# A change to a kernel

A Trainium2 kernel in raw Bass. Each change is traced through the code before it is run; then its result is given, and at the end why.

## The inputs

The reference program's inputs, by name, type and shape:

~~~text
x: float32 [2, 1024, 256]
ctx_1024: float32 [2, 77, 256]
L0_xattn_w_q: float32 [256, 256]
L0_xattn_w_k: float32 [256, 256]
L0_xattn_w_v: float32 [256, 256]
L0_xattn_w_o: float32 [256, 256]
L0_ffn_gate_w: float32 [8, 256]
L0_ffn_w1: float32 [8, 256, 256]
L0_ffn_w2: float32 [8, 256, 256]
L0_ffn_w3: float32 [8, 256, 256]
L0_ffn_sw1: float32 [256, 256]
L0_ffn_sw2: float32 [256, 256]
L0_ffn_sw3: float32 [256, 256]
L0_ffn_expert_bias: float32 [8]
~~~

## The kernel

This version passes the check below. Parts that the changes do not touch are left out, as marked.

~~~python
import numpy as np
import concourse.bass as bass
from concourse import mybir
F32 = mybir.dt.float32
F32R = mybir.dt.float32r
BF16 = mybir.dt.bfloat16
I32 = mybir.dt.int32
U32 = mybir.dt.uint32
ALU = mybir.AluOpType
ACT = mybir.ActivationFunctionType
AXX = mybir.AxisListType.X
P = 128
BATCH, SEQ, DIM = 2, 1024, 256
KEYS, HEADS = 77, 16
HD = DIM // HEADS
TOKENS = BATCH * SEQ
TILES = TOKENS // P
TILES_PER_BATCH = SEQ // P
KT = DIM // P
EXPERTS, TOPK = 8, 2
EPS = 1e-5
BANK = 512
HEADS_PER_BANK = 4
BANK_COLS = HEADS_PER_BANK * KEYS
HALF_COLS = HEADS * KEYS // 2
CHUNKS = -(-HEADS * KEYS // P)
PCOLS = CHUNKS * P
VHEADS = 3
VN = CHUNKS * VHEADS
HV = HD + 1
UP = 2 * DIM
EW = KT * UP + KT * DIM
REGION = TOKENS + P
ROW = DIM + 3
ID_EVEN, SCORE, ID_ODD = DIM, DIM + 1, DIM + 2
RESULTS = TOPK * TOKENS
TILES_B = TOPK * TOKENS // P + EXPERTS - 1
SPLIT_STEPS = 12
SPLIT = EXPERTS * EW // SPLIT_STEPS
SUM_BUFS = 4
LIST_BUFS = 4
FIRST, LAST = -2, TILES + 3
ROUTE_LINKS, ROUTE_SCORES = 10, 8
TABLE_COUNTS, TABLE_TILES = 2, 15
def head_base(c):
    return min(P * c // KEYS, HEADS - VHEADS)
def need(eng, semaphore, value):
    if not isinstance(value, int) or value > 0:
        eng.wait_ge(semaphore, value)
def live(known, shift):
    return known is None or 0 <= known + shift < TILES
def splitting(known):
    return known is None or 2 <= known < 2 + SPLIT_STEPS
def run_phase_a(eng, step):
    for i in range(FIRST, 4):
        step(i, i % 2, i, 0)
    for batch, (lo, hi) in enumerate(((4, TILES_PER_BATCH), (TILES_PER_BATCH, TILES - 2))):
        with eng.Fori(lo // 2, hi // 2) as turn:
            for par in range(2):
                step(turn * 2 + par, par, None, batch)
    for i in range(TILES - 2, LAST):
        step(i, i % 2, i, 1)
def run_phase_b(eng, step):
    for j in range(LIST_BUFS):
        step(j, j, j)
    with eng.Fori(1, (TILES_B - 3) // LIST_BUFS) as turn:
        for buf in range(LIST_BUFS):
            step(turn * LIST_BUFS + buf, buf, None)
    for j in range(TILES_B - 3, TILES_B):
        step(j, j % LIST_BUFS, j)
def cols(n, width=DIM):
    return bass.ds(n * width, width)
def v3(t, a):
    return t.rearrange("p (a b) -> p a b", a=a)
def layer_kernel(nc, x, ctxt, wqt, wkt, wvt, wot, gatet, bias, wffn, out):
    def sb(name, n, dt=F32):
        return nc.alloc_sbuf_tensor(name, [P, n], dt)
    lists = nc.dram_tensor("lists", [EXPERTS * REGION + P, ROW], F32, kind="Internal").ap()
    value_rows = nc.dram_tensor("value_rows", [BATCH, HEADS * KEYS, HD], F32, kind="Internal").ap()
    results = nc.dram_tensor("results", [RESULTS + 2 * P, DIM], F32, kind="Internal").ap()
    resid = sb("resid", TILES * DIM)
    wq, wk, wv, wo = (sb(n, KT * DIM) for n in ("wq", "wk", "wv", "wo"))
    gate_raw = sb("gate_raw", KT * EXPERTS)
    gate_hi = sb("gate_hi", KT * EXPERTS, F32R)
    gate_lo = sb("gate_lo", KT * EXPERTS, F32R)
    bias_b = sb("bias_b", EXPERTS)
    ctx_t = sb("ctx_t", KT * BATCH * KEYS)
    w_stage = sb("w_stage", 2 * SPLIT)
    w_hi = sb("w_hi", (EXPERTS + 1) * EW, F32R)
    w_lo = sb("w_lo", (EXPERTS + 1) * EW, F32R)
# ... lines 91 to 99 left out
    upper = sb("upper", P, BF16)
    ones = sb("ones", P, BF16)
    minus_half = sb("minus_half", 1)
    iota_e = sb("iota_e", EXPERTS)
# ... lines 104 to 106 left out
    pad_rows = sb("pad_rows", ROW)
# ... lines 108 to 117 left out
    xn2 = sb("xn2", 2 * (DIM + 1))
    x2_hi, x2_lo = sb("x2_hi", 2 * DIM, F32R), sb("x2_lo", 2 * DIM, F32R)
    act_s, silu_s, hid = sb("act_s", DIM), sb("silu_s", DIM), sb("hid", 2 * DIM)
    h_hi, h_lo = sb("h_hi", DIM, F32R), sb("h_lo", DIM, F32R)
    th8, score, ranked, top8 = (sb(n, EXPERTS) for n in ("th8", "score", "ranked", "top8"))
    top8_i = sb("top8_i", EXPERTS, U32)
    chosen_f = sb("chosen_f", TOPK)
    picked = sb("picked", TOPK * EXPERTS)
    mask_bf, mask_sum = sb("mask_bf", EXPERTS, BF16), sb("mask_sum", EXPERTS, BF16)
    onehot, picked_r = sb("onehot", 2 * TOPK * EXPERTS), sb("picked_r", TOPK * EXPERTS)
    scores2, ranks2 = sb("scores2", TILES * TOPK), sb("ranks2", TOPK)
    dest_f, dest = sb("dest_f", TOPK), sb("dest", 2 * TOPK, I32)
# ... lines 130 to 132 left out
    v_rows = row_space[:, BATCH * DIM:BATCH * DIM + BATCH * CHUNKS * HD]
    counts, counts_i = sb("counts", EXPERTS), sb("counts_i", EXPERTS, I32)
    over = sb("over", EXPERTS * TILES)
    n_tiles, end_tile, start_tile = (sb(n, EXPERTS) for n in ("n_tiles", "end_tile", "start_tile"))
    passed, passed_n = sb("passed", TILES_B * EXPERTS), sb("passed_n", TILES_B * EXPERTS)
    expert_f, before_f, row_f = (sb(n, TILES_B) for n in ("expert_f", "before_f", "row_f"))
    column_i, row_i = sb("column_i", TILES_B, I32), sb("row_i", TILES_B, I32)
    y_rows = sb("y_rows", 2 * DIM)
    meta = sb("meta", 2 * TILES_B)
    psum = nc.alloc_psum_tensor("psum", [P, 8 * BANK], F32)
    bank = [psum[:, n * BANK:(n + 1) * BANK] for n in range(8)]
    o_b, q_b, t_b, h_b = bank[4:8]
    hidden_b = (h_b, bank[0])
    score_view = (psum[:, 0:4 * BANK].rearrange("p (g c) -> p g c", g=4)[:, :, 0:BANK_COLS]
                  .rearrange("p g (h k) -> p g h k", k=KEYS))
    s = {name: nc.alloc_semaphore(name) for name in (
        "x0_in x_in ctx_in wk_in wq_in wv_in wo_in gate_in bias_in shared_in split_in0 split_in1 "
        "filled masked pads_done k_ps k_out k_low k_masked v_ps v_out v_stored v_in0 v_in1 v_done gate_high gate_low "
        "shared_hi shared_lo split_hi split_lo "
        "ln1_step pow1 xn1 t1_ps t1_out q_ps q_high q_low s_ps maxed subbed exped pt_ps pt_out "
        "pv_ps inv_done normed ot_ps ot_out o_ps x1_done ln2_step pow2 xn2_done "
        "t2_ps x2_high x2_low h_ps tanh_h silu_done hid_done gate_ps tanh_g route_step scaled_done "
        "rank_ps rank_read scat0 scat1 ht_ps h_high h_low y_ps acc_done count_ps table_step dest_step pad_out "
        "b_in0 b_in1 b_in2 b_in3 b_t_ps b_x_high b_x_low b_h_ps b_silu b_hid b_ht_ps b_h_high b_h_low b_y_ps "
        "b_y b_meta b_out0 b_out1 c_in0 c_in1 c_in2 c_in3 c_first c_sum c_out").split()}
    split_in, scat = [s["split_in0"], s["split_in1"]], [s["scat0"], s["scat1"]]
    b_in, b_out = [s[f"b_in{n}"] for n in range(LIST_BUFS)], [s["b_out0"], s["b_out1"]]
    c_in = [s[f"c_in{n}"] for n in range(SUM_BUFS)]
    with nc.Block() as block:
        @block.sync
        def _(sp):
            x_tiles = x.rearrange("(t p) d -> p t d", p=P)
            resid_tiles = resid[:, :].rearrange("p (t d) -> p t d", d=DIM)
            sp.dma_start(wk[:, :], wkt).then_inc(s["wk_in"], 16)
            sp.dma_start(resid_tiles[:, 0:2, :], x_tiles[:, 0:2, :]).then_inc(s["x0_in"], 16)
            sp.dma_start(wv[:, :], wvt).then_inc(s["wv_in"], 16)
            sp.dma_start(wo[:, :], wot).then_inc(s["wo_in"], 16)
            for a in (2, 9):
                sp.dma_start(resid_tiles[:, a:a + 7, :], x_tiles[:, a:a + 7, :]).then_inc(s["x_in"], 16)
            sp.dma_start(w_stage[:, 0:EW], wffn[:, EXPERTS * EW:(EXPERTS + 1) * EW]).then_inc(s["shared_in"], 16)
            sp.wait_ge(s["v_stored"], 16)
            sp.wait_ge(s["filled"], 14)
            full, rest = divmod(HEADS * KEYS, P)
            for b in range(BATCH):
                to = v3(v_rows[:, cols(b, CHUNKS * HD)], CHUNKS)
                sp.dma_start(to[:, 0:full, :], value_rows[b, 0:full * P, :]
                             .rearrange("(c p) d -> p c d", p=P)).then_inc(s[f"v_in{b}"], 16)
                sp.dma_start(to[0:rest, full, :], value_rows[b, full * P:, :]).then_inc(s[f"v_in{b}"], 16)
            sp.wait_ge(s["shared_lo"], 1)
            for n in range(2):
                sp.dma_start(w_stage[:, n * SPLIT:(n + 1) * SPLIT],
                             wffn[:, n * SPLIT:(n + 1) * SPLIT]).then_inc(split_in[n], 16)
            with sp.Fori(0, SPLIT_STEPS // 2 - 1) as turn:
                for par in range(2):
                    sp.wait_ge(s["split_lo"], turn * 2 + par + 1)
                    sp.dma_start(w_stage[:, cols(par, SPLIT)],
                                 wffn[:, cols(turn * 2 + par + 2, SPLIT)]).then_inc(split_in[par], 16)
            sp.wait_ge(s["table_step"], TABLE_COUNTS)
            sp.wait_ge(s["pads_done"], 5)
            for e in range(EXPERTS):
                n_rows = sp.value_load(counts_i[0:1, e:e + 1], min_val=0, max_val=TOKENS)
                sp.dma_start(lists[bass.ds(n_rows + e * REGION, P), :], pad_rows[:, :]).then_inc(s["pad_out"], 16)
            sp.dma_start(lists[EXPERTS * REGION:, :], pad_rows[:, :]).then_inc(s["pad_out"], 16)
            sp.wait_ge(s["pad_out"], 16 * (EXPERTS + 1))
            for par in range(2):
                sp.wait_ge(scat[par], 16 * TOPK * (TILES // 2))
            sp.wait_ge(s["table_step"], TABLE_TILES)
            def load(j, buf, known):
                row = sp.value_load(row_i[0:1, bass.ds(j, 1)], min_val=0, max_val=EXPERTS * REGION)
                need(sp, s["b_t_ps"], j - LIST_BUFS + 1)
                need(sp, s["b_meta"], j - LIST_BUFS + 1)
                sp.dma_start(list_rows[:, cols(buf, ROW)], lists[bass.ds(row, P), :]).then_inc(b_in[buf], 16)
# ... lines 205 to 216 left out
        def _(pool):
# ... lines 218 to 228 left out
            def cut(t, op, fill, base, pattern, per_partition):
                pool.affine_select(out=t, in_=t, compare_op=op, fill=fill, base=base, pattern=[pattern],
                                   channel_multiplier=per_partition).then_inc(s["masked"], 1)
# ... lines 232 to 254 left out
            def scatter(par):
                for k in range(TOPK):
                    n = par * TOPK + k
                    pool.indirect_dma_start(
                        lists, bass.IndirectOffsetOnAxis(ap=dest[:, n:n + 1], axis=0),
                        scaled[:, cols(n, ROW)], None).then_inc(scat[par], 16)
            def step(i, par, known, _):
                if live(known, -1):
                    pool.wait_ge(s["ln2_step"], 3 * i)
                    pool.tensor_tensor(rstd2[:, :], ve2[:, :], minus_half[:, :], ALU.pow).then_inc(s["pow2"], 1)
                if live(known, -3):
                    pool.wait_ge(s["scaled_done"], 3 * TOPK * (i - 2))
                    pool.wait_ge(s["dest_step"], 3 * (i - 2))
                if live(known, 2):
                    pool.wait_ge(s["ln1_step"], 3 * (i + 3))
                    pool.tensor_tensor(rstd1[:, :], ve1[:, :], minus_half[:, :], ALU.pow).then_inc(s["pow1"], 1)
                if live(known, -3):
                    scatter(1 - par)
                if known == -1:
                    pool.wait_ge(s["shared_hi"], 1)
                    pool.tensor_tensor(w_lo[:, cols(EXPERTS, EW)], w_stage[:, 0:EW],
                                       w_hi[:, cols(EXPERTS, EW)].bitcast(F32),
                                       ALU.subtract).then_inc(s["shared_lo"], 1)
                if splitting(known):
                    pool.wait_ge(s["split_hi"], i - 1)
                    pool.tensor_tensor(w_lo[:, cols(i - 2, SPLIT)], w_stage[:, cols(par, SPLIT)],
                                       w_hi[:, cols(i - 2, SPLIT)].bitcast(F32),
                                       ALU.subtract).then_inc(s["split_lo"], 1)
                if live(known, -2):
                    if known == 2:
                        pool.wait_ge(s["pads_done"], 6)
                    pool.wait_ge(s["route_step"], (i - 2) * ROUTE_LINKS + ROUTE_SCORES)
                    need(pool, scat[par], (i - 2 - par) * 8 * TOPK)
                    for k in range(TOPK):
                        n = par * TOPK + k
                        a = n * ROW
                        score_k = scores2[:, cols((i - 2) * TOPK + k, 1)]
                        xs = xn2[:, cols(par, DIM + 1)]
                        pool.tensor_tensor(scaled[:, a:a + DIM], xs[:, 0:DIM],
                                           score_k.to_broadcast([P, DIM]), ALU.mult).then_inc(s["scaled_done"], 1)
                        pool.tensor_tensor(scaled[:, a + SCORE:a + SCORE + 1], xs[:, DIM:DIM + 1],
                                           score_k, ALU.mult).then_inc(s["scaled_done"], 1)
                        id_k = ids[:, cols((i - 2) * TOPK + k, 1)]
                        pool.tensor_copy(scaled[:, a + ID_EVEN:a + ID_ODD + 1:2].bitcast(I32),
                                         id_k.to_broadcast([P, 2])).then_inc(s["scaled_done"], 1)
            run_phase_a(pool, step)
            for j in range(TILES_B):
                par = j % 2
                pool.wait_ge(s["b_y"], j + 1)
                index = meta[:, 2 * j + par:2 * j + par + 1].bitcast(I32)
# ... lines 305 to 308 left out
        def _(act):
# ... lines 310 to 324 left out
            def exponentials(i, g):
                act.wait_ge(s["subbed"], 2 * i + g + 1)
                part = probs[:, cols(g, HALF_COLS)]
                act.activation(part, part, ACT.Exp, scale=float(HD) ** -0.5).then_inc(s["exped"], 1)
            def step(i, par, known, _):
                if live(known, -1):
                    act.wait_ge(s["ot_ps"], i)
                    act.activation(attn_t[:, :], q_b[:, 0:DIM], ACT.Copy).then_inc(s["ot_out"], 1)
                if live(known, 1):
                    act.wait_ge(s["t1_ps"], i + 2)
                    act.activation(xn_t[:, :], q_b[:, 0:DIM], ACT.Copy).then_inc(s["t1_out"], 1)
                if live(known, -2):
                    act.wait_ge(s["t2_ps"], i - 1)
                    act.activation(x2_hi[:, 0:DIM], t_b[:, 0:DIM], ACT.Copy).then_inc(s["x2_high"], 1)
                if live(known, 1):
                    act.wait_ge(s["q_ps"], i + 2)
                    act.activation(q_hi[:, :], q_b[:, 0:DIM], ACT.Copy).then_inc(s["q_high"], 1)
                if live(known, 0):
                    exponentials(i, 0)
                if live(known, -2):
                    act.wait_ge(s["h_ps"], i - 1)
                    need(act, s["silu_done"], i - 2)
                    act.activation(act_s[:, :], h_b[:, 0:DIM], ACT.Tanh, scale=0.5).then_inc(s["tanh_h"], 1)
                if live(known, 0):
                    exponentials(i, 1)
                if live(known, -2):
                    act.wait_ge(s["gate_ps"], i - 1)
                    act.activation(th8[:, :], t_b[:, 0:EXPERTS], ACT.Tanh, scale=0.5).then_inc(s["tanh_g"], 1)
                if live(known, 0):
                    for g in range(3):
                        act.wait_ge(s["pt_ps"], 3 * i + g + 1)
                        n = min(BANK, PCOLS - BANK * g)
                        act.activation(probs_t[:, BANK * g:BANK * g + n], bank[g][:, 0:n],
                                       ACT.Copy).then_inc(s["pt_out"], 1)
                if live(known, -2):
                    act.wait_ge(s["ht_ps"], i - 1)
                    act.activation(h_hi[:, :], t_b[:, 0:DIM], ACT.Copy).then_inc(s["h_high"], 1)
                if splitting(known):
                    act.wait_ge(split_in[par], (i - par) * 8)
                    act.activation(w_hi[:, cols(i - 2, SPLIT)], w_stage[:, cols(par, SPLIT)],
                                   ACT.Copy).then_inc(s["split_hi"], 1)
                if known == -1:
                    act.wait_ge(s["shared_in"], 16)
                    act.activation(w_hi[:, cols(EXPERTS, EW)], w_stage[:, 0:EW], ACT.Copy).then_inc(s["shared_hi"], 1)
            run_phase_a(act, step)
            def x_high(j, par):
                act.wait_ge(s["b_t_ps"], j + 1)
                act.activation(x2_hi[:, cols(par)], q_b[:, 0:DIM], ACT.Copy).then_inc(s["b_x_high"], 1)
            def silu(j, par):
                act.wait_ge(s["b_h_ps"], j + 1)
                need(act, s["b_hid"], j)
                act.activation(act_s[:, :], hidden_b[par][:, 0:DIM], ACT.Silu).then_inc(s["b_silu"], 1)
# ... lines 377 to 400 left out
        def _(dve):
            tt, stt, ts = dve.tensor_tensor, dve.scalar_tensor_tensor, dve.tensor_scalar
            def chain(semaphore, before):
                count = [0]
                def link(ins, until=True):
                    count[0] += 1
                    ins.then_inc(semaphore, 1)
                    if until:
                        dve.wait_ge(semaphore, before + count[0])
                return link
            def values(b):
                dve.wait_ge(s[f"v_in{b}"], 32)
                view = v3(vals[:, cols(b, VN * HV)], VN)
                rows = v3(v_rows[:, cols(b, CHUNKS * HD)], CHUNKS)
                for h in range(VHEADS):
                    tt(view[:, h::VHEADS, 0:HD], rows, val_mask[:, h::VHEADS].unsqueeze(2)
                       .to_broadcast([P, CHUNKS, HD]), ALU.mult).then_inc(s["v_done"], 1)
                dve.tensor_copy(view[:, :, HD:HV], val_mask[:, :].unsqueeze(2)).then_inc(s["v_done"], 1)
            def keys(b):
                for half in range(2):
                    for raw, part in ((k_raw_hi, k_hi), (k_raw_lo, k_lo)):
                        tt(v3(part[:, cols(b * 2 + half, BANK_COLS)], HEADS_PER_BANK),
                           raw[:, cols(half * BATCH + b, KEYS)].bitcast(F32).unsqueeze(1)
                           .to_broadcast([P, HEADS_PER_BANK, KEYS]),
                           head_mask[:, :].unsqueeze(2).to_broadcast([P, HEADS_PER_BANK, KEYS]),
                           ALU.mult).then_inc(s["k_masked"], 1)
            def less_max(g):
                tt(probs[:, cols(g, HALF_COLS)].rearrange("p (b h k) -> p b h k", b=2, k=KEYS),
                   score_view[:, 2 * g:2 * g + 2, :, :],
                   v3(row_max[:, cols(g, HEADS // 2)], 2).unsqueeze(3)
                   .to_broadcast([P, 2, HEADS_PER_BANK, KEYS]), ALU.subtract).then_inc(s["subbed"], 1)
            def step(i, par, known, _):
# ... lines 433 to 474 left out
                if live(known, -2):
                    dve.wait_ge(s["silu_done"], i - 1)
                    stt(hid[:, 0:DIM], silu_s[:, :], 0.5, h_b[:, DIM:2 * DIM], ALU.mult, ALU.mult).then_inc(s["hid_done"], 1)
                if live(known, 2):
                    if known == FIRST:
                        dve.wait_ge(s["x0_in"], 16)
                    if known == 0:
                        dve.wait_ge(s["x_in"], 32)
                    x0 = resid[:, cols(i + 2)]
                    norms.append((s["ln1_step"], (i + 2) * 3, stats1, mv1, ve1))
                    dve.bn_stats(stats1[:, :], x0).then_inc(s["ln1_step"], 1)
# ... lines 486 to 519 left out
                if live(known, -2):
                    dve.wait_ge(s["route_step"], (i - 2) * ROUTE_LINKS + 4)
                    link(dve.tensor_copy(chosen_f[:, :], top8_i[:, 0:TOPK]))
                    link(tt(v3(hot, TOPK), iota_e[:, :].unsqueeze(1).to_broadcast([P, TOPK, EXPERTS]),
                            chosen_f[:, :].unsqueeze(2).to_broadcast([P, TOPK, EXPERTS]), ALU.is_equal), until=False)
                if live(known, 0):
                    dve.wait_ge(s["pv_ps"], i + 1)
                    o_heads = v3(o_b[:, 0:HEADS * HV], HEADS)
                    dve.reciprocal(row_inv[:, :].unsqueeze(2), o_heads[:, :, HD:HV]).then_inc(s["inv_done"], 1)
                if live(known, -2):
                    dve.wait_ge(s["route_step"], (i - 2) * ROUTE_LINKS + 6)
                    link(tt(v3(picked[:, :], TOPK), v3(hot, TOPK),
                            score[:, :].unsqueeze(1).to_broadcast([P, TOPK, EXPERTS]), ALU.mult), until=False)
# ... lines 533 to 548 left out
                if known == FIRST:
# ... lines 550 to 553 left out
                    keys(0)
                    dve.wait_ge(s["gate_high"], 1)
                    tt(gate_lo[:, :], gate_raw[:, :], gate_hi[:, :].bitcast(F32), ALU.subtract).then_inc(s["gate_low"], 1)
                    dve.wait_ge(s["bias_in"], 16)
                    dve.wait_ge(s["filled"], 14)
                if known == -1:
                    dve.wait_ge(s["masked"], 5 + 2 * CHUNKS)
                    values(0)
                if known == 0:
                    keys(1)
                    values(1)
            run_phase_a(dve, step)
            link = chain(s["table_step"], 0)
            dve.wait_ge(s["count_ps"], 1)
            link(dve.tensor_copy(counts[:, :], t_b[:, 0:EXPERTS]))
            link(dve.tensor_copy(counts_i[:, :], counts[:, :]))
            link(tt(v3(over[:, :], EXPERTS), counts[:, :].unsqueeze(2).to_broadcast([P, EXPERTS, TILES]),
                    iota_m[:, :].unsqueeze(1).to_broadcast([P, EXPERTS, TILES]), ALU.is_gt))
            link(dve.tensor_reduce(n_tiles[:, :], v3(over[:, :], EXPERTS), axis=AXX, op=ALU.add))
            link(dve.tensor_tensor_scan(end_tile[:, :], ones_e[:, :], n_tiles[:, :], 0.0, ALU.mult, ALU.add))
            link(tt(start_tile[:, :], end_tile[:, :], n_tiles[:, :], ALU.subtract))
            link(tt(v3(passed[:, :], TILES_B), iota_j[:, :].unsqueeze(2).to_broadcast([P, TILES_B, EXPERTS]),
                    end_tile[:, :].unsqueeze(1).to_broadcast([P, TILES_B, EXPERTS]), ALU.is_ge))
            link(dve.tensor_reduce(expert_f[:, :], v3(passed[:, :], TILES_B), axis=AXX, op=ALU.add))
            link(tt(v3(passed_n[:, :], TILES_B), v3(passed[:, :], TILES_B),
                    n_tiles[:, :].unsqueeze(1).to_broadcast([P, TILES_B, EXPERTS]), ALU.mult))
            link(dve.tensor_reduce(before_f[:, :], v3(passed_n[:, :], TILES_B), axis=AXX, op=ALU.add))
            link(tt(row_f[:, :], iota_j[:, :], before_f[:, :], ALU.subtract))
            link(ts(before_f[:, :], expert_f[:, :], float(REGION), None, ALU.mult))
            link(stt(row_f[:, :], row_f[:, :], float(P), before_f[:, :], ALU.mult, ALU.add))
            link(ts(row_i[:, :], row_f[:, :], float(EXPERTS * REGION), None, ALU.min))
            link(ts(column_i[:, :], expert_f[:, :], float(EXPERTS - 1), float(EW), ALU.min, ALU.mult))
            def x_low(j, par):
                dve.wait_ge(s["b_x_high"], j + 1)
                tt(x2_lo[:, cols(par)], q_b[:, 0:DIM], x2_hi[:, cols(par)].bitcast(F32),
                   ALU.subtract).then_inc(s["b_x_low"], 1)
            def keep_meta(j, buf):
                dve.wait_ge(s["b_t_ps"], j + 1)
                a = buf * ROW + (ID_EVEN, SCORE)[buf % 2]
                dve.tensor_copy(meta[:, cols(j, 2)].bitcast(I32),
                                list_rows[:, a:a + 2].bitcast(I32)).then_inc(s["b_meta"], 1)
            def hidden(j, par):
                dve.wait_ge(s["b_silu"], j + 1)
                need(dve, s["b_ht_ps"], j - 1)
                tt(hid[:, cols(par)], act_s[:, :], hidden_b[par][:, DIM:2 * DIM], ALU.mult).then_inc(s["b_hid"], 1)
            def step_b(j, buf, known):
                par = buf % 2
                dve.wait_ge(s["b_h_high"], j + 1)
                tt(h_lo[:, :], t_b[:, 0:DIM], h_hi[:, :].bitcast(F32), ALU.subtract).then_inc(s["b_h_low"], 1)
                if known is None or known + 3 < TILES_B:
                    x_low(j + 3, 1 - par)
                    keep_meta(j + 3, (buf + 3) % LIST_BUFS)
                if known is None or known + 2 < TILES_B:
                    hidden(j + 2, par)
# ... lines 608 to 622 left out
        def _(pe):
            mm = pe.matmul
            def product(to, stationary, moving, start=True, stop=True):
                (ah, al), (bh, bl) = stationary, moving
                mm(to, ah, bl, start=start, stop=False)
                mm(to, al, bh, start=False, stop=False)
                return mm(to, ah, bh, start=False, stop=stop)
            def transposed(to, rows):
                for kt in range(KT):
                    last = pe.transpose(to[:, cols(kt, P)], rows[:, cols(kt, P)], ident[:, :])
                return last
# ... lines 634 to 641 left out
            def values():
                pe.wait_ge(s["wv_in"], 16)
                for b in range(BATCH):
                    for kt in range(KT):
                        last = mm(bank[0][0:KEYS, cols(b)], ctx_t[:, cols(kt * BATCH + b, KEYS)],
                                  wv[:, cols(kt)], start=kt == 0, stop=kt == KT - 1)
                last.then_inc(s["v_ps"], 1)
            def scores(half, batch):
                for r in range(2):
                    rows = slice(64 * r, 64 * r + 64)
                    q = [t[rows, cols(half, P)] for t in (q_hi, q_lo)]
                    k = [t[rows, cols(batch * 2 + half, BANK_COLS)] for t in (k_hi, k_lo)]
                    last = product(bank[2 * half + r][:, 0:BANK_COLS], q, k)
                return last
            def step(i, par, known, batch):
                if live(known, 0):
                    if known == 0:
                        pe.wait_ge(s["k_masked"], 4)
                        pe.wait_ge(s["v_out"], 1)
                    if known is None and batch == 1:
                        pe.wait_ge(s["k_masked"], 8)
# ... lines 663 to 667 left out
                    transposed(q_b, attn).then_inc(s["ot_ps"], 1)
                if live(known, -3):
                    pe.wait_ge(s["route_step"], (i - 2) * ROUTE_LINKS)
                    mm(t_b[:, 0:EXPERTS], upper[:, :], mask_bf[:, :], start=True, stop=False)
                    mm(t_b[:, 0:EXPERTS], ones[:, :], mask_sum[:, :], start=False, stop=True).then_inc(s["rank_ps"], 1)
                if live(known, 0):
                    scores(1, batch).then_inc(s["s_ps"], 1)
                if live(known, 1):
                    if known == -1:
                        pe.wait_ge(s["masked"], 1)
                    pe.wait_ge(s["xn1"], i + 2)
                    need(pe, s["ot_out"], i)
# ... lines 680 to 701 left out
                if live(known, -2):
                    if known == 2:
                        pe.wait_ge(s["shared_lo"], 1)
                        pe.wait_ge(s["gate_low"], 1)
                    pe.wait_ge(s["x2_low"], i - 1)
                    need(pe, s["acc_done"], i - 2)
                    for kt in range(KT):
                        w = EXPERTS * EW + kt * UP
                        last = product(h_b, [t[:, cols(kt, P)] for t in (x2_hi, x2_lo)],
                                       [t[:, w:w + UP] for t in (w_hi, w_lo)],
                                       start=kt == 0, stop=kt == KT - 1)
                    last.then_inc(s["h_ps"], 1)
                    for kt in range(KT):
                        last = product(t_b[:, 0:EXPERTS], [t[:, cols(kt, P)] for t in (x2_hi, x2_lo)],
                                       [t[:, cols(kt, EXPERTS)] for t in (gate_hi, gate_lo)],
                                       start=kt == 0, stop=kt == KT - 1)
                    last.then_inc(s["gate_ps"], 1)
                if live(known, 0):
                    if known == 0:
                        pe.wait_ge(s["filled"], 14)
                    for c in range(CHUNKS):
                        if c in (0, 4):
# ... lines 724 to 731 left out
                if live(known, 0):
# ... lines 733 to 737 left out
                    for c in range(CHUNKS):
                        if c % 4 == 0:
                            pe.wait_ge(s["pt_out"], 3 * i + c // 4 + 1)
                        last = mm(o_b[:, head_base(c) * HV:(head_base(c) + VHEADS) * HV],
                                  probs_t[:, cols(c, P)], vals[:, cols(batch * CHUNKS + c, VHEADS * HV)],
                                  start=c == 0, stop=c == CHUNKS - 1, skip_group_check=True)
                    last.then_inc(s["pv_ps"], 1)
                if live(known, -2):
                    pe.wait_ge(s["h_low"], i - 1)
                    for kt in range(KT):
                        w = EXPERTS * EW + KT * UP + kt * DIM
                        last = product(h_b[:, 0:DIM], [t[:, cols(kt, P)] for t in (h_hi, h_lo)],
                                       [t[:, w:w + DIM] for t in (w_hi, w_lo)],
                                       start=kt == 0, stop=kt == KT - 1)
                    last.then_inc(s["y_ps"], 1)
            values()
            run_phase_a(pe, step)
            pe.wait_ge(s["rank_read"], TILES)
            mm(t_b[:, 0:EXPERTS], ones[:, :], mask_sum[:, :], start=True, stop=False)
            mm(t_b[:, 0:EXPERTS], ones[:, :], mask_bf[:, :], start=False, stop=True).then_inc(s["count_ps"], 1)
            pe.wait_ge(s["split_lo"], SPLIT_STEPS)
            pe.wait_ge(s["table_step"], TABLE_TILES)
            def rows_transposed(j):
                need(pe, s["b_x_low"], j)
                pe.wait_ge(b_in[j % LIST_BUFS], 16 * (j // LIST_BUFS + 1))
                transposed(q_b, list_rows[:, cols(j % LIST_BUFS, ROW)]).then_inc(s["b_t_ps"], 1)
            def first_column(j):
                return pe.value_load(column_i[0:1, j:j + 1], min_val=0, max_val=(EXPERTS - 1) * EW)
            def gate_up(j, column):
                par = j % 2
                for kt in range(KT):
                    last = product(hidden_b[par], [t[:, par * DIM + kt * P:par * DIM + (kt + 1) * P] for t in (x2_hi, x2_lo)],
                                   [t[:, bass.ds(column + kt * UP, UP)] for t in (w_hi, w_lo)],
                                   start=kt == 0, stop=kt == KT - 1)
                last.then_inc(s["b_h_ps"], 1)
# ... lines 773 to 795 left out
_OUT = ((BATCH, SEQ, DIM), "float32")
def _partition_first(w_t):
    n = w_t.shape[-1]
    return np.ascontiguousarray(w_t.reshape(KT, P, n).transpose(1, 0, 2).reshape(P, KT * n))
def kernel(**inputs):
# ... lines 801 to 805 left out
    def expert(w1, w3, w2):
        up = _partition_first(np.concatenate([w1.T, w3.T], axis=1))
        return np.concatenate([up, _partition_first(w2.T)], axis=1)
# ... lines 809 to 822 left out
    args = [nc.dram_tensor(n, v.shape, mybir.dt.from_np(v.dtype), kind="ExternalInput").ap()
            for n, v in arrays.items()]
    out = nc.dram_tensor("out_x", (TOKENS, DIM), mybir.dt.from_np(np.dtype(_OUT[1])), kind="ExternalOutput").ap()
# ... lines 826 to 829 left out
~~~

## The check

Each version is built for the chip and then run in the instruction-level simulator with its race detector on. The run must end, and the outputs must be finite and agree with the reference within bounds. A version can fail by a data race, a semaphore race, a deadlock, NaN or inf, wrong values, a read of memory that it has not written, or a refusal by the build. The simulator fills memory that was never written with NaN and refuses most reads of bytes that still belong to an earlier tile.

## Change 1, to the kernel above

~~~diff
--- before.py
+++ after.py
@@ -30,7 +30,7 @@
 HV = HD + 1
 UP = 2 * DIM
 EW = KT * UP + KT * DIM
-REGION = TOKENS + P
+REGION = TOKENS + 2 * P
 ROW = DIM + 3
 ID_EVEN, SCORE, ID_ODD = DIM, DIM + 1, DIM + 2
 RESULTS = TOPK * TOKENS
@@ -39,9 +39,10 @@
 SPLIT = EXPERTS * EW // SPLIT_STEPS
 SUM_BUFS = 4
 LIST_BUFS = 4
-FIRST, LAST = -2, TILES + 3
+FIRST, LAST = -2, TILES + 1
 ROUTE_LINKS, ROUTE_SCORES = 10, 8
-TABLE_COUNTS, TABLE_TILES = 2, 15
+LAST_ROUTE_MASK = 8
+TABLE_TILES = 13
 def head_base(c):
     return min(P * c // KEYS, HEADS - VHEADS)
 def need(eng, semaphore, value):
@@ -133,7 +134,7 @@
     v_rows = row_space[:, BATCH * DIM:BATCH * DIM + BATCH * CHUNKS * HD]
     counts, counts_i = sb("counts", EXPERTS), sb("counts_i", EXPERTS, I32)
     over = sb("over", EXPERTS * TILES)
-    n_tiles, end_tile, start_tile = (sb(n, EXPERTS) for n in ("n_tiles", "end_tile", "start_tile"))
+    n_tiles, end_tile = sb("n_tiles", EXPERTS), sb("end_tile", EXPERTS)
     passed, passed_n = sb("passed", TILES_B * EXPERTS), sb("passed_n", TILES_B * EXPERTS)
     expert_f, before_f, row_f = (sb(n, TILES_B) for n in ("expert_f", "before_f", "row_f"))
     column_i, row_i = sb("column_i", TILES_B, I32), sb("row_i", TILES_B, I32)
@@ -146,13 +147,13 @@
     score_view = (psum[:, 0:4 * BANK].rearrange("p (g c) -> p g c", g=4)[:, :, 0:BANK_COLS]
                   .rearrange("p g (h k) -> p g h k", k=KEYS))
     s = {name: nc.alloc_semaphore(name) for name in (
-        "x0_in x_in ctx_in wk_in wq_in wv_in wo_in gate_in bias_in shared_in split_in0 split_in1 "
-        "filled masked pads_done k_ps k_out k_low k_masked v_ps v_out v_stored v_in0 v_in1 v_done gate_high gate_low "
+        "x0_in x1_in x2_in ctx_in wk_in wq_in wv_in wo_in gate_in bias_in shared_in split_in0 split_in1 "
+        "early_counts filled masked pads_done k_ps k_out k_low k_masked v_ps v_out v_stored v_in0 v_in1 v_done gate_high gate_low "
         "shared_hi shared_lo split_hi split_lo "
         "ln1_step pow1 xn1 t1_ps t1_out q_ps q_high q_low s_ps maxed subbed exped pt_ps pt_out "
         "pv_ps inv_done normed ot_ps ot_out o_ps x1_done ln2_step pow2 xn2_done "
         "t2_ps x2_high x2_low h_ps tanh_h silu_done hid_done gate_ps tanh_g route_step scaled_done "
-        "rank_ps rank_read scat0 scat1 ht_ps h_high h_low y_ps acc_done count_ps table_step dest_step pad_out "
+        "rank_ps rank_read scat0 scat1 ht_ps h_high h_low y_ps acc_done table_step dest_step pad_out "
         "b_in0 b_in1 b_in2 b_in3 b_t_ps b_x_high b_x_low b_h_ps b_silu b_hid b_ht_ps b_h_high b_h_low b_y_ps "
         "b_y b_meta b_out0 b_out1 c_in0 c_in1 c_in2 c_in3 c_first c_sum c_out").split()}
     split_in, scat = [s["split_in0"], s["split_in1"]], [s["scat0"], s["scat1"]]
@@ -167,8 +168,7 @@
             sp.dma_start(resid_tiles[:, 0:2, :], x_tiles[:, 0:2, :]).then_inc(s["x0_in"], 16)
             sp.dma_start(wv[:, :], wvt).then_inc(s["wv_in"], 16)
             sp.dma_start(wo[:, :], wot).then_inc(s["wo_in"], 16)
-            for a in (2, 9):
-                sp.dma_start(resid_tiles[:, a:a + 7, :], x_tiles[:, a:a + 7, :]).then_inc(s["x_in"], 16)
+            sp.dma_start(resid_tiles[:, 2:9, :], x_tiles[:, 2:9, :]).then_inc(s["x1_in"], 16)
             sp.dma_start(w_stage[:, 0:EW], wffn[:, EXPERTS * EW:(EXPERTS + 1) * EW]).then_inc(s["shared_in"], 16)
             sp.wait_ge(s["v_stored"], 16)
             sp.wait_ge(s["filled"], 14)
@@ -178,6 +178,7 @@
                 sp.dma_start(to[:, 0:full, :], value_rows[b, 0:full * P, :]
                              .rearrange("(c p) d -> p c d", p=P)).then_inc(s[f"v_in{b}"], 16)
                 sp.dma_start(to[0:rest, full, :], value_rows[b, full * P:, :]).then_inc(s[f"v_in{b}"], 16)
+            sp.dma_start(resid_tiles[:, 9:, :], x_tiles[:, 9:, :]).then_inc(s["x2_in"], 16)
             sp.wait_ge(s["shared_lo"], 1)
             for n in range(2):
                 sp.dma_start(w_stage[:, n * SPLIT:(n + 1) * SPLIT],
@@ -187,11 +188,13 @@
                     sp.wait_ge(s["split_lo"], turn * 2 + par + 1)
                     sp.dma_start(w_stage[:, cols(par, SPLIT)],
                                  wffn[:, cols(turn * 2 + par + 2, SPLIT)]).then_inc(split_in[par], 16)
-            sp.wait_ge(s["table_step"], TABLE_COUNTS)
+            sp.wait_ge(s["early_counts"], 1)
             sp.wait_ge(s["pads_done"], 5)
+            zeros = pad_rows[:, :].unsqueeze(1).to_broadcast([P, 2, ROW])
             for e in range(EXPERTS):
                 n_rows = sp.value_load(counts_i[0:1, e:e + 1], min_val=0, max_val=TOKENS)
-                sp.dma_start(lists[bass.ds(n_rows + e * REGION, P), :], pad_rows[:, :]).then_inc(s["pad_out"], 16)
+                sp.dma_start(lists[bass.ds(n_rows + e * REGION, 2 * P), :]
+                             .rearrange("(a p) d -> p a d", p=P), zeros).then_inc(s["pad_out"], 16)
             sp.dma_start(lists[EXPERTS * REGION:, :], pad_rows[:, :]).then_inc(s["pad_out"], 16)
             sp.wait_ge(s["pad_out"], 16 * (EXPERTS + 1))
             for par in range(2):
@@ -269,6 +272,8 @@
                     pool.wait_ge(s["ln1_step"], 3 * (i + 3))
                     pool.tensor_tensor(rstd1[:, :], ve1[:, :], minus_half[:, :], ALU.pow).then_inc(s["pow1"], 1)
                 if live(known, -3):
+                    if known == TILES + 2:
+                        pool.wait_ge(s["pad_out"], 16 * (EXPERTS + 1))
                     scatter(1 - par)
                 if known == -1:
                     pool.wait_ge(s["shared_hi"], 1)
@@ -283,7 +288,8 @@
                 if live(known, -2):
                     if known == 2:
                         pool.wait_ge(s["pads_done"], 6)
-                    pool.wait_ge(s["route_step"], (i - 2) * ROUTE_LINKS + ROUTE_SCORES)
+                    links = ROUTE_LINKS if known == TILES + 1 else ROUTE_SCORES
+                    pool.wait_ge(s["route_step"], (i - 2) * ROUTE_LINKS + links)
                     need(pool, scat[par], (i - 2 - par) * 8 * TOPK)
                     for k in range(TOPK):
                         n = par * TOPK + k
@@ -298,6 +304,8 @@
                         pool.tensor_copy(scaled[:, a + ID_EVEN:a + ID_ODD + 1:2].bitcast(I32),
                                          id_k.to_broadcast([P, 2])).then_inc(s["scaled_done"], 1)
             run_phase_a(pool, step)
+            for i in (TILES + 1, TILES + 2):
+                step(i, i % 2, i, 1)
             for j in range(TILES_B):
                 par = j % 2
                 pool.wait_ge(s["b_y"], j + 1)
@@ -367,6 +375,15 @@
                     act.wait_ge(s["shared_in"], 16)
                     act.activation(w_hi[:, cols(EXPERTS, EW)], w_stage[:, 0:EW], ACT.Copy).then_inc(s["shared_hi"], 1)
             run_phase_a(act, step)
+            act.wait_ge(s["t2_ps"], TILES)
+            act.activation(x2_hi[:, 0:DIM], t_b[:, 0:DIM], ACT.Copy).then_inc(s["x2_high"], 1)
+            act.wait_ge(s["gate_ps"], TILES)
+            act.activation(th8[:, :], t_b[:, 0:EXPERTS], ACT.Tanh, scale=0.5).then_inc(s["tanh_g"], 1)
+            act.wait_ge(s["h_ps"], TILES)
+            act.wait_ge(s["silu_done"], TILES - 1)
+            act.activation(act_s[:, :], h_b[:, 0:DIM], ACT.Tanh, scale=0.5).then_inc(s["tanh_h"], 1)
+            act.wait_ge(s["ht_ps"], TILES)
+            act.activation(h_hi[:, :], t_b[:, 0:DIM], ACT.Copy).then_inc(s["h_high"], 1)
             def x_high(j, par):
                 act.wait_ge(s["b_t_ps"], j + 1)
                 act.activation(x2_hi[:, cols(par)], q_b[:, 0:DIM], ACT.Copy).then_inc(s["b_x_high"], 1)
@@ -479,7 +496,9 @@
                     if known == FIRST:
                         dve.wait_ge(s["x0_in"], 16)
                     if known == 0:
-                        dve.wait_ge(s["x_in"], 32)
+                        dve.wait_ge(s["x1_in"], 16)
+                    if known == 3:
+                        dve.wait_ge(s["x2_in"], 16)
                     x0 = resid[:, cols(i + 2)]
                     norms.append((s["ln1_step"], (i + 2) * 3, stats1, mv1, ve1))
                     dve.bn_stats(stats1[:, :], x0).then_inc(s["ln1_step"], 1)
@@ -522,6 +541,9 @@
                     link(dve.tensor_copy(chosen_f[:, :], top8_i[:, 0:TOPK]))
                     link(tt(v3(hot, TOPK), iota_e[:, :].unsqueeze(1).to_broadcast([P, TOPK, EXPERTS]),
                             chosen_f[:, :].unsqueeze(2).to_broadcast([P, TOPK, EXPERTS]), ALU.is_equal), until=False)
+                if known == 0:
+                    dve.wait_ge(s["masked"], 5 + 2 * CHUNKS)
+                    values(0)
                 if live(known, 0):
                     dve.wait_ge(s["pv_ps"], i + 1)
                     o_heads = v3(o_b[:, 0:HEADS * HV], HEADS)
@@ -556,33 +578,76 @@
                     tt(gate_lo[:, :], gate_raw[:, :], gate_hi[:, :].bitcast(F32), ALU.subtract).then_inc(s["gate_low"], 1)
                     dve.wait_ge(s["bias_in"], 16)
                     dve.wait_ge(s["filled"], 14)
-                if known == -1:
-                    dve.wait_ge(s["masked"], 5 + 2 * CHUNKS)
-                    values(0)
                 if known == 0:
                     keys(1)
                     values(1)
             run_phase_a(dve, step)
+            last = TILES - 1
+            dve.wait_ge(s["rank_ps"], last)
+            dve.tensor_copy(counts_i[:, :], t_b[:, EXPERTS:2 * EXPERTS]).then_inc(s["early_counts"], 1)
+            def ranks_read(t, source):
+                dve.wait_ge(s["rank_ps"], t + 1)
+                tt(v3(picked_r[:, :], TOPK), v3(onehot[:, cols(t % 2, TOPK * EXPERTS)], TOPK),
+                   source[:, 0:EXPERTS].unsqueeze(1).to_broadcast([P, TOPK, EXPERTS]),
+                   ALU.mult).then_inc(s["rank_read"], 1)
+                dve.wait_ge(s["rank_read"], t + 1)
+            ranks_read(last - 1, t_b)
+            place = chain(s["dest_step"], (last - 1) * 3)
+            place(dve.tensor_reduce(ranks2[:, :], v3(picked_r[:, :], TOPK), axis=AXX, op=ALU.add))
+            place(stt(dest_f[:, :], chosen_f[:, :], float(REGION), ranks2[:, :], ALU.mult, ALU.add), until=False)
+            dve.wait_ge(s["x2_high"], TILES)
+            tt(x2_lo[:, 0:DIM], t_b[:, 0:DIM], x2_hi[:, 0:DIM].bitcast(F32), ALU.subtract).then_inc(s["x2_low"], 1)
+            dve.wait_ge(s["dest_step"], (last - 1) * 3 + 2)
+            dve.wait_ge(s["scaled_done"], 3 * TOPK * last)
+            place(dve.tensor_copy(dest[:, cols(1 - last % 2, TOPK)], dest_f[:, :]), until=False)
+            link = chain(s["route_step"], last * ROUTE_LINKS)
+            hot = onehot[:, cols(last % 2, TOPK * EXPERTS)]
+            dve.wait_ge(s["tanh_g"], TILES)
+            link(ts(score[:, :], th8[:, :], 0.5, 0.5, ALU.mult, ALU.add))
+            link(tt(ranked[:, :], score[:, :], bias_b[:, :], ALU.add))
+            link(dve.max(top8[:, :], ranked[:, :]))
+            link(dve.max_index(top8_i[:, :], top8[:, :], ranked[:, :]))
+            link(dve.tensor_copy(chosen_f[:, :], top8_i[:, 0:TOPK]))
+            link(tt(v3(hot, TOPK), iota_e[:, :].unsqueeze(1).to_broadcast([P, TOPK, EXPERTS]),
+                    chosen_f[:, :].unsqueeze(2).to_broadcast([P, TOPK, EXPERTS]), ALU.is_equal), until=False)
+            link(tt(mask_sum[:, :], mask_sum[:, :], mask_bf[:, :], ALU.add))
+            link(tt(mask_bf[:, :], hot[:, 0:EXPERTS], hot[:, EXPERTS:], ALU.add), until=False)
+            link(tt(v3(picked[:, :], TOPK), v3(hot, TOPK),
+                    score[:, :].unsqueeze(1).to_broadcast([P, TOPK, EXPERTS]), ALU.mult))
+            link(dve.tensor_reduce(scores2[:, cols(last, TOPK)], v3(picked[:, :], TOPK), axis=AXX, op=ALU.add),
+                 until=False)
+            ranks_read(last, bank[1])
+            place = chain(s["dest_step"], last * 3)
+            place(dve.tensor_reduce(ranks2[:, :], v3(picked_r[:, :], TOPK), axis=AXX, op=ALU.add))
+            place(stt(dest_f[:, :], chosen_f[:, :], float(REGION), ranks2[:, :], ALU.mult, ALU.add))
+            dve.wait_ge(s["scaled_done"], 3 * TOPK * TILES)
+            place(dve.tensor_copy(dest[:, cols(last % 2, TOPK)], dest_f[:, :]), until=False)
+            dve.wait_ge(s["tanh_h"], TILES)
+            stt(silu_s[:, :], act_s[:, :], 1.0, h_b[:, 0:DIM], ALU.add, ALU.mult).then_inc(s["silu_done"], 1)
+            dve.wait_ge(s["silu_done"], TILES)
+            stt(hid[:, 0:DIM], silu_s[:, :], 0.5, h_b[:, DIM:2 * DIM], ALU.mult, ALU.mult).then_inc(s["hid_done"], 1)
             link = chain(s["table_step"], 0)
-            dve.wait_ge(s["count_ps"], 1)
-            link(dve.tensor_copy(counts[:, :], t_b[:, 0:EXPERTS]))
-            link(dve.tensor_copy(counts_i[:, :], counts[:, :]))
+            link(dve.tensor_copy(counts[:, :], bank[1][:, EXPERTS:2 * EXPERTS]))
             link(tt(v3(over[:, :], EXPERTS), counts[:, :].unsqueeze(2).to_broadcast([P, EXPERTS, TILES]),
                     iota_m[:, :].unsqueeze(1).to_broadcast([P, EXPERTS, TILES]), ALU.is_gt))
             link(dve.tensor_reduce(n_tiles[:, :], v3(over[:, :], EXPERTS), axis=AXX, op=ALU.add))
+            dve.wait_ge(s["h_high"], TILES)
+            tt(h_lo[:, :], t_b[:, 0:DIM], h_hi[:, :].bitcast(F32), ALU.subtract).then_inc(s["h_low"], 1)
             link(dve.tensor_tensor_scan(end_tile[:, :], ones_e[:, :], n_tiles[:, :], 0.0, ALU.mult, ALU.add))
-            link(tt(start_tile[:, :], end_tile[:, :], n_tiles[:, :], ALU.subtract))
             link(tt(v3(passed[:, :], TILES_B), iota_j[:, :].unsqueeze(2).to_broadcast([P, TILES_B, EXPERTS]),
                     end_tile[:, :].unsqueeze(1).to_broadcast([P, TILES_B, EXPERTS]), ALU.is_ge))
-            link(dve.tensor_reduce(expert_f[:, :], v3(passed[:, :], TILES_B), axis=AXX, op=ALU.add))
+            link(dve.tensor_reduce(expert_f[:, :], v3(passed[:, :], TILES_B), axis=AXX, op=ALU.add), until=False)
             link(tt(v3(passed_n[:, :], TILES_B), v3(passed[:, :], TILES_B),
                     n_tiles[:, :].unsqueeze(1).to_broadcast([P, TILES_B, EXPERTS]), ALU.mult))
             link(dve.tensor_reduce(before_f[:, :], v3(passed_n[:, :], TILES_B), axis=AXX, op=ALU.add))
             link(tt(row_f[:, :], iota_j[:, :], before_f[:, :], ALU.subtract))
             link(ts(before_f[:, :], expert_f[:, :], float(REGION), None, ALU.mult))
             link(stt(row_f[:, :], row_f[:, :], float(P), before_f[:, :], ALU.mult, ALU.add))
-            link(ts(row_i[:, :], row_f[:, :], float(EXPERTS * REGION), None, ALU.min))
-            link(ts(column_i[:, :], expert_f[:, :], float(EXPERTS - 1), float(EW), ALU.min, ALU.mult))
+            link(ts(row_i[:, :], row_f[:, :], float(EXPERTS * REGION), None, ALU.min), until=False)
+            link(ts(column_i[:, :], expert_f[:, :], float(EXPERTS - 1), float(EW), ALU.min, ALU.mult), until=False)
+            dve.wait_ge(s["y_ps"], TILES)
+            x2 = resid[:, cols(last)]
+            tt(x2, x2, h_b[:, 0:DIM], ALU.add).then_inc(s["acc_done"], 1)
             def x_low(j, par):
                 dve.wait_ge(s["b_x_high"], j + 1)
                 tt(x2_lo[:, cols(par)], q_b[:, 0:DIM], x2_hi[:, cols(par)].bitcast(F32),
@@ -653,6 +718,34 @@
                     k = [t[rows, cols(batch * 2 + half, BANK_COLS)] for t in (k_hi, k_lo)]
                     last = product(bank[2 * half + r][:, 0:BANK_COLS], q, k)
                 return last
+            def shared_gate_up():
+                for kt in range(KT):
+                    w = EXPERTS * EW + kt * UP
+                    last = product(h_b, [t[:, cols(kt, P)] for t in (x2_hi, x2_lo)],
+                                   [t[:, w:w + UP] for t in (w_hi, w_lo)],
+                                   start=kt == 0, stop=kt == KT - 1)
+                return last
+            def shared_down():
+                for kt in range(KT):
+                    w = EXPERTS * EW + KT * UP + kt * DIM
+                    last = product(h_b[:, 0:DIM], [t[:, cols(kt, P)] for t in (h_hi, h_lo)],
+                                   [t[:, w:w + DIM] for t in (w_hi, w_lo)],
+                                   start=kt == 0, stop=kt == KT - 1)
+                return last
+            def router():
+                for kt in range(KT):
+                    last = product(t_b[:, 0:EXPERTS], [t[:, cols(kt, P)] for t in (x2_hi, x2_lo)],
+                                   [t[:, cols(kt, EXPERTS)] for t in (gate_hi, gate_lo)],
+                                   start=kt == 0, stop=kt == KT - 1)
+                return last
+            def ranks(to):
+                mm(to, upper[:, :], mask_bf[:, :], start=True, stop=False)
+                return mm(to, ones[:, :], mask_sum[:, :], start=False, stop=True)
+            def counts_and_ranks(t, to, links):
+                pe.wait_ge(s["route_step"], t * ROUTE_LINKS + links)
+                mm(to[:, EXPERTS:2 * EXPERTS], ones[:, :], mask_sum[:, :], start=True, stop=False)
+                mm(to[:, EXPERTS:2 * EXPERTS], ones[:, :], mask_bf[:, :], start=False, stop=True)
+                ranks(to[:, 0:EXPERTS]).then_inc(s["rank_ps"], 1)
             def step(i, par, known, batch):
                 if live(known, 0):
                     if known == 0:
@@ -668,8 +761,7 @@
                     transposed(q_b, attn).then_inc(s["ot_ps"], 1)
                 if live(known, -3):
                     pe.wait_ge(s["route_step"], (i - 2) * ROUTE_LINKS)
-                    mm(t_b[:, 0:EXPERTS], upper[:, :], mask_bf[:, :], start=True, stop=False)
-                    mm(t_b[:, 0:EXPERTS], ones[:, :], mask_sum[:, :], start=False, stop=True).then_inc(s["rank_ps"], 1)
+                    ranks(t_b[:, 0:EXPERTS]).then_inc(s["rank_ps"], 1)
                 if live(known, 0):
                     scores(1, batch).then_inc(s["s_ps"], 1)
                 if live(known, 1):
@@ -705,17 +797,8 @@
                         pe.wait_ge(s["gate_low"], 1)
                     pe.wait_ge(s["x2_low"], i - 1)
                     need(pe, s["acc_done"], i - 2)
-                    for kt in range(KT):
-                        w = EXPERTS * EW + kt * UP
-                        last = product(h_b, [t[:, cols(kt, P)] for t in (x2_hi, x2_lo)],
-                                       [t[:, w:w + UP] for t in (w_hi, w_lo)],
-                                       start=kt == 0, stop=kt == KT - 1)
-                    last.then_inc(s["h_ps"], 1)
-                    for kt in range(KT):
-                        last = product(t_b[:, 0:EXPERTS], [t[:, cols(kt, P)] for t in (x2_hi, x2_lo)],
-                                       [t[:, cols(kt, EXPERTS)] for t in (gate_hi, gate_lo)],
-                                       start=kt == 0, stop=kt == KT - 1)
-                    last.then_inc(s["gate_ps"], 1)
+                    shared_gate_up().then_inc(s["h_ps"], 1)
+                    router().then_inc(s["gate_ps"], 1)
                 if live(known, 0):
                     if known == 0:
                         pe.wait_ge(s["filled"], 14)
@@ -744,17 +827,24 @@
                     last.then_inc(s["pv_ps"], 1)
                 if live(known, -2):
                     pe.wait_ge(s["h_low"], i - 1)
-                    for kt in range(KT):
-                        w = EXPERTS * EW + KT * UP + kt * DIM
-                        last = product(h_b[:, 0:DIM], [t[:, cols(kt, P)] for t in (h_hi, h_lo)],
-                                       [t[:, w:w + DIM] for t in (w_hi, w_lo)],
-                                       start=kt == 0, stop=kt == KT - 1)
-                    last.then_inc(s["y_ps"], 1)
+                    shared_down().then_inc(s["y_ps"], 1)
             values()
             run_phase_a(pe, step)
-            pe.wait_ge(s["rank_read"], TILES)
-            mm(t_b[:, 0:EXPERTS], ones[:, :], mask_sum[:, :], start=True, stop=False)
-            mm(t_b[:, 0:EXPERTS], ones[:, :], mask_bf[:, :], start=False, stop=True).then_inc(s["count_ps"], 1)
+            last_tile = TILES - 1
+            counts_and_ranks(last_tile - 1, t_b, ROUTE_LINKS)
+            pe.wait_ge(s["xn2_done"], TILES)
+            pe.wait_ge(s["rank_read"], last_tile)
+            transposed(t_b, xn2[:, cols(last_tile % 2, DIM + 1)]).then_inc(s["t2_ps"], 1)
+            pe.wait_ge(s["x2_low"], TILES)
+            router().then_inc(s["gate_ps"], 1)
+            pe.wait_ge(s["acc_done"], last_tile)
+            shared_gate_up().then_inc(s["h_ps"], 1)
+            counts_and_ranks(last_tile, bank[1], LAST_ROUTE_MASK)
+            pe.wait_ge(s["hid_done"], TILES)
+            pe.wait_ge(s["tanh_g"], TILES)
+            transposed(t_b, hid).then_inc(s["ht_ps"], 1)
+            pe.wait_ge(s["h_low"], TILES)
+            shared_down().then_inc(s["y_ps"], 1)
             pe.wait_ge(s["split_lo"], SPLIT_STEPS)
             pe.wait_ge(s["table_step"], TABLE_TILES)
             def rows_transposed(j):
~~~

### Trace

1. Hunks in order.
- `REGION` 2176 → 2304 (DRAM `lists`).
- `LAST` 19 → 17; `TABLE_TILES` 15 → 13; `LAST_ROUTE_MASK` = 8; `start_tile` is dropped.
- Semaphores: `x_in` becomes `x1_in`/`x2_in`, `early_counts` is added, `count_ps` removed.
- sync: the second `resid` load moves after the `v_in` loads; pads wait on `early_counts` and cover 256 rows each.
- Pool: a `pad_out` wait before the last scatter, another route link count, two explicit steps 17 and 18.
- ACT: four activations in a tail over `t_b`, `h_b`.
- DVE: waits on `x1_in`/`x2_in`, `values(0)` moves into step 0, long tail, table shortened.
- PE: helpers factored out; tail using `t_b`, `h_b`, `bank[1]`.

2. Ranges. `run_phase_a` now covers steps -2..16. Step 16 handles tile 15 at shift -1, tile 14 at -2, tile 13 at -3. Left over: rank, dest and scatter of tile 14, and route, scaling, rank, dest, scatter and shared expert of tile 15. Splitting covers steps 2..13, inside the range. Semaphores total about 105, below the 256 on the core, of which some are reserved.

3. `resid` loads. `x1_in` covers tiles 2..8; DVE waits at step 0, which reads tile 2, and steps 0..6 reach tile 8. Tile 9 is read at step 7, in the Fori; `known == 3` waits `x2_in` 16 before it. The load sits behind `v_stored` and `filled`, which `values(0)` in step 0 needs through `v_in0` anyway. Closed.

4. Does `values(0)` now come too late? PE needs it for tile 0's `pv_ps`, and DVE issues it just before `dve.wait_ge(s["pv_ps"], i + 1)`. It precedes `keys(1)`, `values(1)`, so `v_done` still counts 4 then 8. The PE wait is in lines 733-737, left out; the DVE order gives no cycle.

5. Early counts. PE `counts_and_ranks(14, t_b, 10)` waits `route_step` 150, so `mask_sum` holds tiles 0..13 and `mask_bf` tile 14. The counts group goes to columns 8:16, closed by stop; the ranks group then starts in columns 0:8. The Trainium skill (PSUM) says `first_mm` clears bits over the bank, not data, so the finished counts survive. `t_b` was free: step 16 ended with `h_low` 15, and the earlier ACT reads precede it.

6. Do 256 pad rows suffice? Tile 15 adds at most 128 rows to an expert, since its two choices differ. With early count c and final count f ≤ c+128, phase B reads below f+128 ≤ c+256. Largest c is 1920, end 2176 < 2304, so there is no overlap with the next region; even `max_val` 2048 fits. Rows of tiles 0..14 lie below c. Tile 15's rows do overlap the pads: Pool step 18 waits `pad_out` 144, nine DMAs of 16, before `scatter`. The source is [P,2,ROW] with a repeated middle dim, the destination p,a,d; a repeated source is allowed. Closed.

7. Pool steps. Step 17: shift -3 waits `scaled_done` 90 and `dest_step` 45, scatters parity 0. DVE writes `dest[:, cols(0, 2)]` for tile 14 as link 45, after `scaled_done` 90, which Pool reached past `scat[0]` ≥ 224 (seven even tiles × 32); tile 12's index reads are over. Then it waits `route_step` 160 and `scat[1]` 224 and scales parity 1. Step 18 waits `scaled_done` 96, `dest_step` 48. Pool step 17 does not wait on tile 15's dest, so DVE's `scaled_done` 96 wait resolves.

8. Route links of tile 15: score 151, ranked 152, max 153, index 154, chosen 155, hot 156, `mask_sum` 157 with a wait, `mask_bf` 158, picked 159 with a wait, scores 160. `mask_sum` is issued right behind hot, but does not read it; `mask_bf` comes after the wait for 157. PE waits 158, Pool 160. PE's reads of the old masks finished before `rank_ps` 15, which DVE waited for. `chosen_f` is overwritten after the wait for `dest_step` 44. Closed.

9. Can the PE transpose into `t_b` hit the `counts_i` copy? PE waits `rank_read` 15, raised by the multiply behind the copy on DVE. The VectorE page says an op drains before the next starts, unless the next is not held, and warns about read-after-write; this is a read finished before a later instruction completes. Both ops read `t_b` from partition 0 and write SBUF from partition 0, so a start-quadrant hold is not what is relied on; the later op's completion increment follows the earlier op's reads in the strict FIFO pipe. It closes on that order.

10. Remaining tail, `t_b`: t2 → ACT `x2_high` 16 → DVE `x2_low` 16 → PE router → ACT `tanh_g` 16 → PE waits `tanh_g`, `hid_done`, writes ht → `h_high` → `h_low`. Each writer waits for the last reader. ACT and DVE never read it together: `x2_low` waits `x2_high`, and `h_low` waits `h_high`.

11. `h_b`: gate_up waits `acc_done` 15, then ACT tanh → DVE silu → hid → `hid_done` 16 → PE down after `h_low` → `y_ps` 16 → DVE acc. Tile 14's acc lies in left-out DVE lines; no printed line shows which step holds it. `need(pe, s["acc_done"], i - 2)` fits either place. The same holds for `xn2_done` 16.

12. `bank[1]`: last used for tile 15's probabilities; PE waited `pt_out` 48 before the last pv products. Ranks and total counts (tiles 0..15) are written once; DVE waits `rank_ps` 16 and then reads ranks and `counts`. PE works in `t_b` and `h_b` after that. No collision among printed lines.

13. Cycle check. DVE waits `rank_ps` 16 before silu; PE reaches it after router and gate_up, needing only `x2_low`, `acc_done`, `route_step` 158. ACT does the gate tanh before waiting `h_ps`. DVE waits `h_high` in mid-table; PE ht needs only `hid_done`, issued before. PE waits `table_step` after shared_down, so DVE's `y_ps` wait resolves. sync needs `early_counts` only. No cycle.

14. Table: counts 1, over 2, n_tiles 3, end_tile 4, passed 5, expert_f 6, passed_n 7, before 8, row_f 9, before 10, row_f 11, row_i 12, column_i 13. It matches 13. `expert_f` is unwaited but read only at link 10, after the wait for 7. `counts_i` is written once.

15. Acc of tile 15 now follows the table, so could phase B's `gate_up(0)` overwrite `h_b` first? Its data need `x2_lo`, written by `x_low(0)` on DVE after the acc. The PE wait for `b_x_low` is in `rows_transposed`, whose calls are in left-out lines 773-795, but the product cannot be right without it. ACT's `x_high` waits `b_t_ps`, behind all PE reads of `x2_hi`.

16. Weighing: no fault found on printed lines. The riskiest new access is tile 15's scatter over pad rows, closed by the `pad_out` wait of `16 * (EXPERTS + 1)` at step 18. Residual risk lies in the unseen place of tile 14's acc and in the detector's handling of the dynamic pad writes. The forecast is a pass.

Verdict before the run: it passes the check (chance of passing: 83 in 100).

### Result

The version passed the check.

## Why change 1 passed

A near version deadlocked:

~~~text
DeadlockException: Deadlock detected!
simulate(): machine quiescent with 21 timeline(s) still parked — deadlock:
  core 0 I-1508: parked on SemWait { wait: SyncWait { sync_type: semaphore, id: 184, ant_name: Some("b_t_ps"), wait_mode: sem_ge_imm, wait_value: Some(1), wait_reg: None }, receive_overhead_ns: 8 }
  core 0 I-229: parked on SemWait { wait: SyncWait { sync_type: semaphore, id: 177, ant_name: Some("table_step"), wait_mode: sem_ge_imm, wait_value: Some(14), wait_reg: None }, receive_overhead_ns: 0 }
[cut]
~~~

From that version to this one:

~~~diff
--- before.py
+++ after.py
@@ -43,5 +43,5 @@
 ROUTE_LINKS, ROUTE_SCORES = 10, 8
 LAST_ROUTE_MASK = 8
-TABLE_TILES = 14
+TABLE_TILES = 13
 def head_base(c):
     return min(P * c // KEYS, HEADS - VHEADS)
~~~

The easiest place to break is the end of the `table_step` chain. `TABLE_TILES` is a hand-kept count of the table's links. The kernel before the change had 15. This change removes two: `counts_i` is now copied under `early_counts`, and `start_tile` is gone. Thirteen remain: counts, over, n_tiles, end_tile, passed, expert_f, passed_n, before_f, row_f, before_f, row_f, row_i, column_i. `until=False` drops only the wait, because `ins.then_inc(semaphore, 1)` still runs.

PE and sync both wait for `TABLE_TILES` before reading `column_i` and `row_i`. With 13, both waits are met. Thirteen also covers `column_i`, the last write.

The near version differs only in `TABLE_TILES = 14`. No fourteenth increment exists, and its message shows I-229 parked on `table_step` with `wait_value: Some(14)`. Likely that is the PE or sync wait; the message does not name the engine. I-1508, parked on `b_t_ps` at 1, likely follows, since `rows_transposed` stands behind the PE wait. The deciding rule comes from the code and the message: a wait value must not exceed the increments its semaphore gets.

The new scatter is kept right by `pool.wait_ge(s["pad_out"], 16 * (EXPERTS + 1))`; removing it is not run.

On a chip. No chip run of this version is shown, and a pass in the simulator leaves that open.

The trace in hindsight. The forecast was right. Step 14 decided it: it lists the thirteen links and matches them with `TABLE_TILES`. Step 13 reaches the order that lets PE pass its own waits.

False: step 13, "sync needs `early_counts` only". Before the pads, sync also waits `pads_done` 5; afterwards `pad_out` 144, 256 on each of `scat[0]` and `scat[1]`, and `table_step` 13. No cycle follows, because Pool's last scatter needs `pad_out`, which sync raises before it waits for `scat`. The same step says that PE's ht "needs only `hid_done`"; PE also waits `tanh_g` 16 there, which DVE's score link has already waited for, so again no cycle follows.

Also false: step 14, "read only at link 10". `column_i`, link 13, reads `expert_f` too. Both reads come after the wait for 7, so the conclusion stands.

Step 11 left tile 14's accumulation and `xn2_done` open, and step 15 rested on the left-out calls of `rows_transposed`, which holds the `b_x_low` wait. The pass settles these for the simulator only.

To carry over. When links are added to or removed from a counted chain, recount every increment, those with `until=False` included, and compare the total with each constant waited for: too high deadlocks, and too low can let a reader pass before the last write.
